# A change to a kernel

A Trainium2 kernel in raw Bass. Each change is traced through the code before it is run; then its result is given, and at the end why.

## The inputs

From the reference program:

~~~python
kernel_name = 'mk_seq_preln_d1_jaxref_r4_102af7'
~~~

The reference program's inputs, by name, type and shape:

~~~text
L0_attn_x: float32 [8, 512, 256]
L0_attn_qkv_w: float32 [768, 256]
L0_attn_out_w: float32 [256, 256]
L0_ffn_w1_w: float32 [1024, 256]
L0_ffn_w1_s: float32 [1024]
L0_ffn_w2_w: float32 [1024, 256]
L0_ffn_w2_s: float32 [1024]
L0_ffn_h1_w: float32 [1024, 1024]
L0_ffn_h1_s: float32 [1024]
L0_ffn_h2_w: float32 [1024, 1024]
L0_ffn_h2_s: float32 [1024]
L0_ffn_w3_w: float32 [256, 1024]
L0_ffn_w3_s: float32 [256]
~~~

## The kernel

This version passes the check below. Parts that the changes do not touch are left out, as marked.

~~~python
import concourse.bass as bass
from concourse import mybir
from contextlib import ExitStack
F32 = mybir.dt.float32
F32R = mybir.dt.float32r
U16 = mybir.dt.uint16
I32 = mybir.dt.int32
ALU = mybir.AluOpType
ACT = mybir.ActivationFunctionType
AX = mybir.AxisListType
P = 128
NB, SEQ, EMB = 8, 512, 256
HEADS, HD = 16, 16
HID = 1024
NT = SEQ // P
NF = EMB // P
NH = HID // P
HPT = P // HD
NGLOB = 4
SCALE = HD ** -0.5
LN_EPS = 1e-5
FAR_OFF = 3.0e38
UH = 4
UNITS = NT * HEADS // UH
GROUPS = HEADS // UH
LATER = UNITS - GROUPS
FAR = UNITS - 2 * GROUPS
KEYS = 2 * P
COLS = KEYS + NGLOB
SM_RING = 3
STAT_RING = 4
PARTS = 4
PAIRS = HEADS // 2
SPLIT_SCALE = (-SCALE, 1.0)
Q_PARTS, K_PARTS = (0, 0, 1, 1), (2, 3, 2, 3)
SAVES = PARTS
# ... lines 37 to 40 left out
HALF = SEQ // 2
STEPS = UNITS + NT
SLOTS, SLOT = NH, HID
H1_AT, H2_AT, DN_AT, UP_AT = 0, NH, 2 * NH, 2 * NH + 2
CHUNKS = UP_AT + 4
# ... lines 46 to 58 stand in the diff
        engine.wait_ge(semaphore, value)
def layer_kernel(nc, x, qkvT, outT, ffn_w, ffn_s, s3row, rope, mask, small, out):
# ... lines 61 to 65 left out
    W_UP, W_H1 = 0, 2 * NF * HID
    W_H2 = W_H1 + NH * HID
    W_DN = W_H2 + NH * HID
    def chunk_of_weights(n):
        if n < DN_AT:
            layer, m = divmod(n, NH)
            at = (W_H1, W_H2)[layer]
            return ffn_w[:, at:at + NH * HID].rearrange("p (k o) -> p k o", o=HID)[:, :, m * P:(m + 1) * P]
        if n < UP_AT:
            at = W_DN + (n - DN_AT) * SLOT
            return ffn_w[:, at:at + SLOT].rearrange("p (k o) -> p k o", o=P)
        m = 2 * (n - UP_AT)
        return ffn_w[:, W_UP:W_H1].rearrange("p (u o) -> p u o", o=HID)[:, :, m * P:(m + 2) * P]
    ctx = ExitStack()
    with ctx:
        def sem(name):
            return ctx.enter_context(nc.semaphore(name))
        base = (nc.sbuf_base + 31) // 32 * 32
        arena_bytes = (nc.sbuf_usable_end - base) // 32 * 32 - 64
        ctx.enter_context(nc.sbuf_tensor("arena", [P, arena_bytes // 4], F32))
        used = [base]
        def sb(name, shape, dt=F32, at=None):
            size = 4
            for n in shape[1:]:
                size *= n
            if at is None:
                at = used[0]
                used[0] = (at + size + 31) // 32 * 32
                assert used[0] <= base + arena_bytes, (name, used[0] - base, arena_bytes)
            return nc.alloc_sbuf_tensor_at(name, shape, dt, offset=at)
        W = sb("W", [P, SLOTS, SLOT], F32R)
# ... lines 97 to 99 left out
        b_at = used[0]
# ... lines 101 to 103 left out
        a_act = sb("a_act", [P, NH, SEQ], at=a_at + NH * SEQ * 4)
        b_sum = sb("b_sum", [P, NH, SEQ], at=b_at)
        b_act = sb("b_act", [P, NH, SEQ], at=b_at + NH * SEQ * 4)
        x2_hi = sb("x2_hi", [P, NF, SEQ], F32R, at=b_at)
# ... lines 108 to 117 stand in the diff
        rot = sb("rot", [P, 2, SEQ], at=x_at)
        x1 = sb("x1", [P, NT, EMB])
        y_at = used[0]
        y_acc = sb("y_acc", [P, NT, EMB])
# ... lines 122 to 124 left out
        xnT = sb("xnT", [P, NF, SEQ])
        q = sb("q", [P, NF, SEQ])
        k_at = used[0]
        k = sb("k", [P, NF, SEQ])
        xn2 = sb("xn2", [P, NT, EMB], at=k_at)
# ... lines 130 to 135 stand in the diff
        xnG = sb("xnG", [P, NF, HEADS, NGLOB])
# ... lines 137 to 152 left out
        ve2 = sb("ve2", [P, NT])
# ... lines 154 to 160 stand in the diff
        s3 = sb("s3", [P, EMB])
        cos_sin = sb("cos_sin", [P, 2, SEQ])
        msk = sb("msk", [P, 2, KEYS])
        consts = sb("consts", [P, small.shape[1]])
        vg_mask = sb("vg_mask", [HEADS * NGLOB, HEADS])
        at = 0
# ... lines 167 to 170 left out
        minus_half = consts[:, at:at + 1]
        at += 1
        assert at + UH * NGLOB + 4 * UH == small.shape[1]
        def unit_scores(n, lo=0, hi=KEYS):
            return Sm[:, n % SM_RING, :, lo:hi]
        bank = [ctx.enter_context(nc.psum_tensor(f"bank{i}", [P, 512], F32)) for i in range(8)]
# ... lines 177 to 190 stand in the diff
        x1_loaded = sem("x1_loaded")
        y_copied = sem("y_copied")
        y_stored = sem("y_stored")
        split_saved = [[sem(f"split_saved{f}{kind}") for kind in "qk"] for f in range(NF)]
# ... lines 195 to 197 left out
        low_added = sem("low_added")
        low_summed = sem("low_summed")
        low_found = sem("low_found")
        low_ready = sem("low_ready")
# ... lines 202 to 221 left out
        v_done = sem("v_done")
        v_kept = sem("v_kept")
# ... lines 224 to 263 left out
        down_done = sem("down_done")
# ... lines 265 to 271 stand in the diff
            return r + 2 < NB
# ... lines 273 to 276 left out
        def _(sp):
            def save_split(b, f, kind):
                sp.wait_ge(split_done, 2 * NF * b + 2 * f + kind + 1)
                if b >= 2:
                    if kind:
                        sp.wait_ge(k_stacked[f], 16 * (b - 1))
                    else:
                        sp.wait_ge(q_stacked[f], 32 * NT * (b - 1))
# ... lines 285 to 291 stand in the diff
                used = UNITS * b + GROUPS * (t - 1) + GROUPS // NF * (f + 1)
                wait(sp, s_done, 2 * used)
                pairs = slice(f * PAIRS // NF, (f + 1) * PAIRS // NF)
                for half in range(2):
                    rows = slice(half * PARTS * HD, (half + 1) * PARTS * HD)
                    sp.dma_start(Qs[rows, pairs, half, :].bitcast(F32),
                                 qk_scratch[b % 2][f][0].rearrange("s p c -> p s c")[rows, :, t * P:(t + 1) * P])\
                        .then_inc(q_stacked[f], 16)
            def load_keys(b, f):
                sp.wait_ge(split_saved[f][1], 16 * SAVES * (b + 1))
                wait(sp, s_done, HALVES * b)
                sp.dma_start(Ks[:, f * PAIRS // NF:(f + 1) * PAIRS // NF, :].bitcast(F32),
                             qk_scratch[b % 2][f][1].rearrange("s p c -> p s c")).then_inc(k_stacked[f], 16)
            def load_first_stacks(b):
                for f in range(NF):
                    load_queries(b, 0, f)
                    load_keys(b, f)
            def save_weights(n):
                src = chunk_of_weights(n)
                sp.dma_start(w_scratch[:, n * SLOT:(n + 1) * SLOT].rearrange("p (k o) -> p k o", o=src.shape[2]), src)\
                    .then_inc(scratch_written[n], 16)
            def load_weights(n, slot):
# ... lines 314 to 329 stand in the diff
            def load_x1(b):
# ... lines 331 to 338 left out
            def copy_x1(b):
                if b:
                    sp.wait_ge(y_stored, 16 * NT * b)
                else:
                    sp.wait_ge(low_summed, CHECKS + 1)
                sp.wait_ge(x1_added, NT * (b + 1))
# ... lines 345 to 350 stand in the diff
                    if r >= 0:
                        sp.wait_ge(deep_done, deep + n + 1)
                        if n < NH:
                            load_weights(H2_AT + n, n)
                        elif n - NH in DN_SLOTS:
                            load_weights(DN_AT + n - NH, n - NH)
                        elif r + 1 < NB:
                            if n - NH in UP_SLOTS:
# ... lines 359 to 394 stand in the diff
            for n in OTHERS[4:]:
                save_weights(n)
# ... lines 397 to 412 left out
        def _(pe):
            def misc_free(r, name):
                if r == -2:
# ... lines 416 to 422 stand in the diff
                    else:
                        before = (r - 1, "n3") if r >= 0 else (-2, "vg")
# ... lines 425 to 432 left out
                wait(pe, done, count)
            def ln1_transposes(r, half):
                b = r + 2
                misc_free(r, f"t{half}")
                for t in (2 * half, 2 * half + 1):
                    pe.wait_ge(xn1_done, NT * b + t + 1)
                    for f in range(NF):
                        mm = nc.tensor.transpose(MISC[:, f * 2 * P + t % 2 * P:f * 2 * P + (t % 2 + 1) * P],
                                                 x_in[:, t, f * P:(f + 1) * P], ident)
                mm.then_inc(ln1_turned, 1)
            def qk_projection(r, n):
                b, f, kind = r + 2, n // 2, n % 2
                if b:
                    misc_free(r, f"qk{n}")
                if n == 0:
                    pe.wait_ge(xnT_done, NF * (b + 1))
                col = kind * EMB + f * P
                for kk in range(NF):
                    mm = nc.tensor.matmul(qk_bank(b, n)[:, :], qkv_w[:, kk, col:col + P], xnT[:, kk, :],
                                          start=(kk == 0), stop=(kk == NF - 1))
                mm.then_inc(qk_done, 1)
            def global_scores(r):
# ... lines 455 to 457 left out
                for i in range(2):
                    for f in range(NF):
                        col = (i * NF + f) * HPT * NGLOB
# ... lines 461 to 475 stand in the diff
                b = r + 2
                misc_free(r, "vg")
                pe.wait_ge(xg_done, b + 1)
                for kk in range(NF):
                    mm = nc.tensor.matmul(MISC[0:HEADS * NGLOB, 0:EMB],
                                          xnG[:, kk, :, :].rearrange("p h j -> p (h j)"),
                                          qkv_w[:, kk, 2 * EMB:3 * EMB], start=(kk == 0), stop=(kk == NF - 1))
                mm.then_inc(vg_done, 1)
# ... lines 484 to 557 left out
            def out_projection(r, i):
# ... lines 559 to 561 left out
                for f in range(NF):
                    mm = nc.tensor.matmul(MISC[:, 0:EMB], featT[:, f, i * P:(i + 1) * P], out_w[:, f, :],
                                          start=(f == 0), stop=(f == NF - 1))
                mm.then_inc(o_done, 1)
            def ln2_transposes(r, i):
# ... lines 567 to 569 left out
                for f in range(NF):
                    mm = nc.tensor.transpose(MISC[:, f * P:(f + 1) * P], xn2[:, i, f * P:(f + 1) * P], ident)
                mm.then_inc(ln2_turned, 1)
            def gated_tile(r, s, general):
                half, m = s // NH, s % NH
                if s < 4:
                    if r:
# ... lines 577 to 582 stand in the diff
                    pe.wait_ge(x2lo_done, NT * r + NT // 2 * (half + 1))
                slot = UP_SLOTS[m // 2]
                if half == 0 and m % 2 == 0:
                    if r:
                        pe.wait_ge(w_loaded[slot], 16 * 3 * r)
                    elif m == 0:
                        pe.wait_ge(w_placed, SLOTS)
                cols = slice(half * HALF, (half + 1) * HALF)
                for u in range(2):
                    for kk in range(NF):
                        col = ((u * NF + kk) * 2 + m % 2) * P
                        lhsT = W[:, slot, col:col + P]
                        for part, h in enumerate((x2_hi, x2_lo)):
# ... lines 596 to 598 left out
                            mm = nc.tensor.matmul(bank[DOWN_BANKS[s % 4]][:, u * HALF:(u + 1) * HALF],
# ... lines 600 to 630 left out
            def down_tile(r, t, general):
# ... lines 632 to 638 left out
                if t == 0:
                    for slot in DN_SLOTS:
                        pe.wait_ge(w_loaded[slot], 16 * (3 * r + 2))
                for kk in range(NH):
                    if t == 0:
                        pe.wait_ge(deep_split, DEEP * r + NH + kk + 1)
                    rhs = W[:, kk // 4, kk % 4 * EMB:(kk % 4 + 1) * EMB]
                    for part, h in enumerate((a_hi, a_lo)):
# ... lines 647 to 649 left out
                        mm = nc.tensor.matmul(bank[DOWN_BANKS[t]][:, 0:EMB], lhsT,
                                              rhs.bitcast(F32) if general else rhs,
# ... lines 652 to 657 stand in the diff
                    scores(a, n)
                if with_f and n < DEEP:
                    deep_quarter(r, n, 0, general)
# ... lines 661 to 674 left out
                if with_f and n < DEEP:
# ... lines 676 to 686 stand in the diff
                        out_projection(r, i)
                    if n == 13:
# ... lines 689 to 699 stand in the diff
            ln1_transposes(-2, 1)
            pe.wait_ge(qkv_loaded, 16)
            for n in range(2 * NF):
                qk_projection(-2, n)
# ... lines 704 to 726 stand in the diff
                act.wait_ge(ln1_turned, NF * (r + 2) + half + 1)
                nc.scalar.copy(xnT[:, :, half * HALF:(half + 1) * HALF],
                               MISC[:, :].rearrange("p (f q) -> p f q", f=NF)).then_inc(xnT_done, 1)
# ... lines 730 to 737 stand in the diff
                if b:
                    act.wait_ge(pv_done, UNITS * b)
                else:
                    act.wait_ge(v_zeroed, 2)
                for t in range(NT):
# ... lines 743 to 749 stand in the diff
                act.wait_ge(s_free, HALVES * a + 2 * n + 2)
# ... lines 751 to 765 left out
            def keep_globals(a, i):
                act.wait_ge(glob_turned, 2 * a + i + 1)
                wait(act, pv_done, UNITS * a + (3 * GROUPS if i else 0))
                nc.scalar.copy(PgT[:, :], MISC[0:HEADS * NGLOB, 0:P]).then_inc(glob_kept, 1)
# ... lines 770 to 775 left out
            def keep_x2hi(a, i):
# ... lines 777 to 785 stand in the diff
                else:
                    act.wait_ge(late_seen, SLOTS - 1)
                    halves = seen[:, :].bitcast(U16)[:, 0:2 * SLOT:2]
                wait(act, low_summed, n)
                nc.scalar.activation(halves if n == CHECKS else junk[:, :], halves, ACT.Copy,
                                     accum_out=low_sum[:, n:n + 1]).then_inc(low_summed, 1)
            def gated(r):
                def up_hi(s):
                    half, m = s // NH, s % NH
                    cols = slice(half * HALF, (half + 1) * HALF)
                    act.wait_ge(mul_done, GATED * r + s + 1)
                    nc.scalar.copy(a_hi[:, m, cols], a_act[:, m, cols]).then_inc(uphi_done, 1)
# ... lines 798 to 807 left out
                up_hi(GATED - 1)
# ... lines 809 to 818 stand in the diff
                        if n == 14:
# ... lines 820 to 832 left out
                    if with_f and n % NH == 6 and n < 2 * NH:
# ... lines 834 to 852 stand in the diff
                gated(r)
                beside_attention(r)
        @block.vector
        def _(dve):
            def ln1_stats(b, t):
                if t == 0:
                    dve.wait_ge(x_loaded, 16 * (b + 1))
# ... lines 860 to 862 left out
            def ln1_apply(b, t):
                dve.wait_ge(rstd1_done, NT * b + t + 1)
                nc.vector.tensor_scalar(x_in[:, t, :], x_in[:, t, :], mv1[:, t, 0:1], rstd1[:, t:t + 1],
                                        ALU.subtract, ALU.mult).then_inc(xn1_done, 1)
            def rotary(b, n):
                dst = (q, k)[n % 2][:, n // 2, :]
                dve.wait_ge(qk_done, 2 * NF * b + n + 1)
                if n >= 2:
                    dve.wait_ge(rope_done, 2 * NF * b + n - 1)
                nc.vector.tensor_tensor(dst, qk_bank(b, n)[:, :], cos_sin[:, 0, :], ALU.mult).then_inc(cos_done, 1)
                nc.vector.stream_shuffle(rot[:, n % 2, :], qk_bank(b, n)[:, :], [p ^ 1 for p in range(32)])\
                    .then_inc(rot_done, 1)
# ... lines 875 to 882 stand in the diff
                nc.vector.tensor_tensor(
                    Kg[:, :, :, :], k[:, :, 0:NGLOB].unsqueeze(2).broadcast_to([P, NF, HPT, NGLOB]),
                    headmask.unsqueeze(1).unsqueeze(3).broadcast_to([P, NF, HPT, NGLOB]), ALU.mult).then_inc(kg_done, 1)
            def keep_global_scores(b):
                dve.wait_ge(g_done, b + 1)
                wait(dve, gs_current, b)
# ... lines 889 to 925 left out
            def inverse_sums(a, i):
                dve.wait_ge(exp_done, UNITS * a + GROUPS * (i + 1))
                wait(dve, rinv_spread, NT * a + i)
                nc.vector.reciprocal(rinv[:, :], rowsum[:, i % 2, :]).then_inc(rinv_done, 1)
# ... lines 930 to 935 stand in the diff
                dve.wait_ge(pv_done, UNITS * a + GROUPS * (i + 1))
                nc.vector.tensor_copy(inv_sum[:, :], bank[7][:, EMB:2 * EMB]).then_inc(inv_done, 1)
# ... lines 938 to 942 left out
            def residual(a, i):
# ... lines 944 to 946 left out
                nc.vector.tensor_tensor(x1[:, i, :], x1[:, i, :], MISC[:, 0:EMB], ALU.add).then_inc(x1_added, 1)
# ... lines 948 to 951 left out
            def ln2_apply(a, i):
                dve.wait_ge(rstd2_done, NT * a + i + 1)
                nc.vector.tensor_scalar(xn2[:, i, :], x1[:, i, :], mv2[:, i, 0:1], rstd2[:, i:i + 1],
                                        ALU.subtract, ALU.mult).then_inc(xn2_done, 1)
# ... lines 956 to 960 left out
            def keep_sum(r, n):
                layer, m = n // NH, n % NH
                dve.wait_ge(deep_done, DEEP * r + n + 1)
                nc.vector.tensor_scalar((b_sum, a_sum)[layer][:, m, :], bank[n % 2][:, :],
                                        scales[:, 2 + layer, m:m + 1], None, ALU.mult).then_inc(sum_kept, 1)
            def finish_y(r, t):
                ps = bank[DOWN_BANKS[t]][:, 0:EMB]
                dve.wait_ge(down_done, NT * r + t + 1)
                nc.vector.tensor_tensor(ps, ps, s3[:, :], ALU.mult).then_inc(down_scaled, 1)
# ... lines 970 to 972 left out
                nc.vector.tensor_tensor(y_acc[:, t, :], y_acc[:, t, :], ps, ALU.add).then_inc(y_done, 1)
# ... lines 974 to 991 stand in the diff
                    if s == 2:
                        ln2_apply(r, NT - 1)
                    dve.wait_ge(silu_done, GATED * r + s + 1)
                    nc.vector.scalar_tensor_tensor(a_act[:, m, half * HALF:(half + 1) * HALF],
                                                   bank[DOWN_BANKS[s % 4]][:, HALF:SEQ], scales[:, 1, m:m + 1],
                                                   silu[:, s % 4, :], ALU.mult, ALU.mult).then_inc(mul_done, 1)
                    if s == 2:
                        keep_x2lo(r, NT - 1)
# ... lines 1000 to 1010 stand in the diff
# ... lines 1011 to 1023 left out
                        if n == UNITS + 1:
                            ln2_apply(a, 2)
                        if n in (UNITS + 2, UNITS + 3):
                            keep_x2lo(a, n - UNITS - 1)
# ... lines 1028 to 1047 stand in the diff
                    finish_y(r, NT - 1)
                if with_q:
# ... lines 1050 to 1058 left out
            for n in range(2 * NF):
                rotary(0, n)
                if n:
                    split_lo(0, n - 1)
            global_keys(0)
            split_lo(0, 2 * NF - 1)
# ... lines 1065 to 1073 stand in the diff
        @block.gpsimd
        def _(pool):
            def rsqrt(b, t, mv, ve, rstd, stats, ve_done, done):
# ... lines 1077 to 1079 left out
                nc.gpsimd.tensor_tensor(rstd[:, t:t + 1], ve[:, t:t + 1], minus_half, ALU.pow).then_inc(done, 1)
# ... lines 1081 to 1088 left out
            def rotary(b, n):
                dst = (q, k)[n % 2][:, n // 2, :]
                pool.wait_ge(rot_done, 2 * NF * b + n + 1)
                nc.gpsimd.tensor_tensor(rot[:, n % 2, :], rot[:, n % 2, :], cos_sin[:, 1, :], ALU.mult)\
                    .then_inc(sin_done, 1)
                pool.wait_ge(sin_done, 2 * NF * b + n + 1)
                pool.wait_ge(cos_done, 2 * NF * b + n + 1)
                nc.gpsimd.tensor_tensor(dst, dst, rot[:, n % 2, :], ALU.add).then_inc(rope_done, 1)
# ... lines 1097 to 1116 left out
            def pack_global(a, n):
                i, g = n // GROUPS, n % GROUPS
                pool.wait_ge(exp_done, UNITS * a + n + 1)
                if g == 0:
                    wait(pool, glob_turned, 2 * (a - 1) + i - 1)
                nc.gpsimd.tensor_copy(Pg[:, i - 2, g // 2, :, g % 2, :], Sm[:, n % SM_RING, :, KEYS:COLS])\
                    .then_inc(pg_done, 1)
            def ln2(a, i):
                rsqrt(a, i, mv2, ve2, rstd2, mv2_done, ve2_done, rstd2_done)
                if i >= NT - 2:
                    return
                pool.wait_ge(rstd2_done, NT * a + i + 1)
                if i == 0 and a + 1 < NB:
                    pool.wait_ge(split_done, 2 * NF * (a + 2))
                    pool.wait_ge(kg_done, a + 2)
# ... lines 1132 to 1139 stand in the diff
                for m in range(*GELU_TILES[part]):
                    nc.gpsimd.tensor_tensor(lo[:, m, :], full[:, m, :], hi[:, m, :].bitcast(F32), ALU.subtract)\
                        .then_inc(deep_split, 1)
            def gated(r):
                ln2(r, NT - 1)
                for s in range(GATED):
                    half, m = s // NH, s % NH
                    cols = slice(half * HALF, (half + 1) * HALF)
                    pool.wait_ge(uphi_done, GATED * r + s + 1)
                    nc.gpsimd.tensor_tensor(a_lo[:, m, cols], a_act[:, m, cols], a_hi[:, m, cols].bitcast(F32),
                                            ALU.subtract).then_inc(up_split, 1)
# ... lines 1151 to 1156 stand in the diff
                    if with_a:
                        if 2 * GROUPS <= n + 1 < UNITS:
                            place_global(a, n + 1)
                        if (i := tile_at(n, 5)) is not None:
# ... lines 1161 to 1172 stand in the diff
                        deep_lo(r, n // NH, 1)
                    if with_a and 2 * GROUPS <= n - 1 < UNITS:
                        pack_global(a, n - 1)
                    if with_q and n == UNITS:
                        take_global_scores(b)
# ... lines 1178 to 1181 left out
            for half in range(2):
                rows = slice((1 - half) * PARTS * HD, (2 - half) * PARTS * HD)
                wait(pool, q_zeroed, half)
                nc.gpsimd.memset(Qs[rows, :, half, :].bitcast(F32), 0.0).then_inc(q_zeroed, 1)
# ... lines 1186 to 1189 left out
            pool.wait_ge(rope_loaded, 16)
# ... lines 1191 to 1197 stand in the diff
                gated(r)
                beside_attention(r)
# ... lines 1200 to 1208 left out
def masks(np):
    qi, kj = np.arange(P)[:, None], np.arange(P)[None, :]
    before, own = np.where(kj >= qi, 0.0, FAR_OFF), np.where(kj <= qi, 0.0, FAR_OFF)
# ... lines 1212 to 1215 left out
    minus_half = np.full((P, 1), -0.5, np.float32)
    pick = np.zeros((P, UH * NGLOB), np.float32)
    pick[:NGLOB] = np.tile(np.eye(NGLOB, dtype=np.float32), (1, UH))
    vg = np.zeros((P, 2, UH, 2), np.float32)
# ... lines 1220 to 1232 left out
    order = (heads[:, None] * HD + np.arange(HD)[None, :]).reshape(-1)
    qkv = given["L0_attn_qkv_w"]
    qkv = np.concatenate([qkv[:2 * EMB], qkv[2 * EMB:][order]], 0)
    ffn_w = np.concatenate([tiled(given[f"L0_ffn_{n}_w"].T).reshape(P, -1) for n in ("w1", "w2", "h1", "h2", "w3")], 1)
# ... lines 1237 to 1252 left out
~~~

## The check

Each version is built for the chip and then run in the instruction-level simulator with its race detector on. The run must end, and the outputs must be finite and agree with the reference within bounds. A version can fail by a data race, a semaphore race, a deadlock, NaN or inf, wrong values, a read of memory that it has not written, or a refusal by the build. The simulator fills memory that was never written with NaN and refuses most reads of bytes that still belong to an earlier tile.

## Change 1, to the kernel above

~~~diff
--- before.py
+++ after.py
@@ -46,13 +46,15 @@
 DN_SLOTS, UP_SLOTS = (0, 1), (2, 3, 4, 5)
 FIRST = {0: H1_AT, 1: H1_AT + 1, 2: UP_AT, 3: UP_AT + 1, 4: UP_AT + 2, 5: UP_AT + 3, 6: H1_AT + 6, 7: H1_AT + 7}
 OTHERS = [n for n in range(CHUNKS) if n not in FIRST.values()]
-EARLY = 6
-CHECKS = (SLOTS + EARLY) // 2
+CHECKS = (SLOTS + 6) // 2
+SHIFT, KNOWN = 3, UNITS
 DOWN_BANKS = (2, 3, 0, 1)
 GELU_TILES = ((0, 4), (4, 6), (6, 7), (7, 8))
 BEFORE = ("t0", "t1", "gs", "vg")
 ROUND = ("t0", "t1", "qk0", "qk1", "qk2", "qk3", "o0", "gs", "o1", "pg0", "o2", "n0", "pg1", "n1", "n2", "o3",
          "vg", "n3")
+OPENING = ("t0", "t1", "qk0", "qk1", "o0", "qk2", "qk3", "gs", "o1", "pg0", "o2", "n0", "pg1", "n1", "n2", "o3",
+           "vg", "n3")
 LN1_STEPS, QK_STEP, GS_STEP = (1, 2), 3, 8
 def wait(engine, semaphore, value):
     if value > 0:
@@ -108,10 +110,11 @@
         x2_lo = sb("x2_lo", [P, NF, SEQ], F32R, at=b_at + NF * SEQ * 4)
         silu = sb("silu", [P, 4, HALF], at=b_at + 2 * NF * SEQ * 4)
         stage_a = sb("stage_a", [P, SLOTS, SLOT], at=a_at)
-        stage_b = sb("stage_b", [P, EARLY, SLOT], at=b_at + 2 * NF * SEQ * 4)
+        stage_b = sb("stage_b", [P, 6, SLOT], at=b_at + 2 * NF * SEQ * 4)
         Ks = sb("Ks", [P, PAIRS, SEQ], F32R)
         Qs = sb("Qs", [P, PAIRS, 2, P], F32R)
         Sm = sb("Sm", [P, SM_RING, UH, COLS])
+        pt_at = used[0]
         PT = sb("PT", [P, 2, 2, UH, P])
         x_at = used[0]
         x_in = sb("x_in", [P, NT, EMB])
@@ -130,6 +133,7 @@
         v_even = sb("v_even", [P, NT, EMB])
         v_odd = sb("v_odd", [P, NT, EMB])
         split = sb("split", [P, 4, SEQ], F32R)
+        split_first = sb("split_first", [P, 4, SEQ], F32R, at=pt_at)
         inv_sum = sb("inv_sum", [P, EMB])
         rinv_wide = sb("rinv_wide", [P, HEADS, HD])
         Vg = sb("Vg", [HEADS * NGLOB, EMB])
@@ -154,7 +158,7 @@
         rstd2 = sb("rstd2", [P, NT])
         low_sum = sb("low_sum", [P, CHECKS + 1])
         low_all = sb("low_all", [P, 1])
-        low_int = sb("low_int", [1, 1], I32)
+        exact_int = sb("exact_int", [1, 1], I32)
         qkv_w = sb("qkv_w", [P, NF, 3 * EMB])
         out_w = sb("out_w", [P, NF, EMB])
         scales = sb("scales", [P, 4, NH])
@@ -177,14 +181,23 @@
         MISC = bank[6]
         def qk_bank(b, n):
             return MISC if b else bank[n]
+        def v_bank(b, t):
+            if b == 1:
+                return bank[t // 2][:, t % 2 * EMB:(t % 2 + 1) * EMB]
+            return bank[4 + t % 2][:, 0:EMB]
+        def parts_of(b, f):
+            return split_first if (b, f) == (0, 1) else split
         consts_loaded = sem("consts_loaded")
         qkv_loaded = sem("qkv_loaded")
         rope_loaded = sem("rope_loaded")
+        msk_loaded = sem("msk_loaded")
         attn_loaded = sem("attn_loaded")
         scratch_written = [sem(f"scratch_written{n}") for n in range(CHUNKS)]
         w_loaded = [sem(f"w_loaded{n}") for n in range(SLOTS)]
-        stage_loaded = [sem(f"stage_loaded{n}") for n in range(CHECKS)]
-        late_loaded = [sem(f"late_loaded{n}") for n in range(SLOTS)]
+        h1_staged = [sem(f"h1_staged{n}") for n in range(2)]
+        up_staged = sem("up_staged")
+        dn_staged = sem("dn_staged")
+        h2_staged = [sem(f"h2_staged{n}") for n in range(NH // 2)]
         w_placed = sem("w_placed")
         late_seen = sem("late_seen")
         x_loaded = sem("x_loaded")
@@ -265,7 +278,7 @@
         down_scaled = sem("down_scaled")
         y_done = sem("y_done")
         block = ctx.enter_context(nc.Block())
-        N_CONST = 4
+        N_CONST = 3
         def has_a(r):
             return r + 1 < NB
         def has_q(r):
@@ -285,7 +298,7 @@
                 rows = qk_scratch[b % 2][f][kind].rearrange("s (e a d) c -> a s e d c", e=2, a=PARTS)
                 for part, source in enumerate((Q_PARTS, K_PARTS)[kind]):
                     sp.dma_start(rows[part].rearrange("s e d c -> (s e) d c"),
-                                 split[:, source, :].bitcast(F32)).then_inc(split_saved[f][kind], 16)
+                                 parts_of(b, f)[:, source, :].bitcast(F32)).then_inc(split_saved[f][kind], 16)
             def load_queries(b, t, f):
                 if t == 0:
                     sp.wait_ge(split_saved[f][0], 16 * SAVES * (b + 1))
@@ -314,16 +327,6 @@
                 sp.wait_ge(scratch_written[n], 16)
                 sp.dma_start(W[:, slot, :].bitcast(F32), w_scratch[:, n * SLOT:(n + 1) * SLOT])\
                     .then_inc(w_loaded[slot], 16)
-            def stage_weights(j):
-                src = chunk_of_weights(FIRST[j] if j < SLOTS else OTHERS[j - SLOTS])
-                dst = stage_a[:, j, :] if j < SLOTS else stage_b[:, j - SLOTS, :]
-                sp.dma_start(dst.rearrange("p (k o) -> p k o", o=src.shape[2]), src).then_inc(stage_loaded[j // 2], 16)
-            def stage_late(j):
-                sp.wait_ge(low_summed, j // 2 + 1)
-                sp.wait_ge(w_placed, j + 1)
-                src = chunk_of_weights(OTHERS[EARLY + j])
-                sp.dma_start(stage_a[:, j, :].rearrange("p (k o) -> p k o", o=src.shape[2]), src)\
-                    .then_inc(late_loaded[j], 16)
             def load_x(b):
                 wait(sp, rope_done, 2 * NF * b)
                 sp.dma_start(x_in[:, :, :], x_v[b]).then_inc(x_loaded, 16)
@@ -345,6 +348,7 @@
                 sp.dma_start(y_acc[:, :, :], x1[:, :, :]).then_inc(y_copied, 16)
             def beside_attention(r):
                 deep = max(r, 0) * DEEP
+                shift = 0 if r >= 0 else SHIFT
                 for n in range(UNITS):
                     if has_a(r) and n % 2 and n < LATER:
                         load_queries(r + 1, n // GROUPS + 1, n % GROUPS // 2)
@@ -359,36 +363,39 @@
                                 load_weights(UP_AT + UP_SLOTS.index(n - NH), n - NH)
                             else:
                                 load_weights(H1_AT + n - NH, n - NH)
-                    if r == -1:
-                        if n < SLOTS:
-                            stage_late(n)
-                        elif n < SLOTS + 4:
-                            save_weights(OTHERS[n - SLOTS])
                     if r == 0 and 4 <= n < 4 + SLOTS:
                         save_weights(FIRST[n - 4])
-                    if has_q(r):
+                    if r >= 0 and has_q(r):
                         if n in (4, 5, 6, 7):
                             save_split(r + 2, (n - 4) // 2, n % 2)
                         if n == 8 and r + 3 < NB:
                             load_x(r + 3)
+                    if r == -1:
+                        if n in (9, 11, 12, 13):
+                            save_split(1, n // 12, int(n in (11, 13)))
+                        if n == 12:
+                            load_x(2)
+                        if n >= 14:
+                            save_weights(OTHERS[2 * n - 28])
+                            save_weights(OTHERS[2 * n - 27])
                 if has_q(r):
                     load_first_stacks(r + 2)
             sp.dma_start(x_in[:, :, :], x_v[0]).then_inc(x_loaded, 16)
             sp.dma_start(consts[:, :], small).then_inc(consts_loaded, 16)
             sp.dma_start(qkv_w[:, :, :], qkvT).then_inc(qkv_loaded, 16)
             sp.dma_start(cos_sin[:, :, :], rope).then_inc(rope_loaded, 16)
-            for j in range(SLOTS):
-                stage_weights(j)
-            sp.dma_start(msk[:, :, :], mask).then_inc(attn_loaded, 16)
+            sp.dma_start(msk[:, :, :], mask).then_inc(msk_loaded, 16)
+            for kind in range(2):
+                save_split(0, 0, kind)
+            save_split(0, 1, 0)
+            load_queries(0, 0, 0)
+            load_keys(0, 0)
+            save_split(0, 1, 1)
+            load_queries(0, 0, 1)
+            load_keys(0, 1)
             sp.dma_start(out_w[:, :, :], outT).then_inc(attn_loaded, 16)
             sp.dma_start(scales[:, :, :], ffn_s).then_inc(attn_loaded, 16)
             sp.dma_start(s3[:, :], s3row.broadcast_to([P, EMB])).then_inc(attn_loaded, 16)
-            for j in range(SLOTS, SLOTS + EARLY):
-                stage_weights(j)
-            for f in range(NF):
-                for kind in range(2):
-                    save_split(0, f, kind)
-            load_first_stacks(0)
             load_x(1)
             load_x1(0)
             beside_attention(-1)
@@ -416,7 +423,7 @@
                     order, n = BEFORE, BEFORE.index(name)
                     before = (r, order[n - 1]) if n else None
                 else:
-                    order = [u for u in ROUND if has_q(r) or u[0] in "opn"]
+                    order = [u for u in (ROUND if r >= 0 else OPENING) if has_q(r) or u[0] in "opn"]
                     n = order.index(name)
                     if n:
                         before = (r, order[n - 1])
@@ -461,15 +468,18 @@
                         mm = nc.tensor.matmul(MISC[:, col:col + HPT * NGLOB], q[:, f, (i + 2) * P:(i + 3) * P],
                                               Kg[:, f, :, :].rearrange("p h j -> p (h j)"), start=True, stop=True)
                 mm.then_inc(g_done, 1)
-            def v_projection(r):
+            def v_projection(r, tiles=range(NT)):
                 b = r + 2
-                for t in range(NT):
-                    if t < 2:
+                for t in tiles:
+                    if b == 1:
+                        if t == 0:
+                            pe.wait_ge(low_ready, 1)
+                    elif t < 2:
                         wait(pe, (prev_kept, cur_kept)[t], (LATER, UNITS)[t] * (b - 1))
                     else:
                         pe.wait_ge(v_kept, 2 * NT * b + 2 * (t - 1))
                     for kk in range(NF):
-                        mm = nc.tensor.matmul(bank[4 + t % 2][:, 0:EMB], xnT[:, kk, t * P:(t + 1) * P],
+                        mm = nc.tensor.matmul(v_bank(b, t), xnT[:, kk, t * P:(t + 1) * P],
                                               qkv_w[:, kk, 2 * EMB:3 * EMB], start=(kk == 0), stop=(kk == NF - 1))
                     mm.then_inc(v_done, 1)
             def values_of_first(r):
@@ -577,6 +587,8 @@
                         pe.wait_ge(y_done, NT * (r - 1) + s + 1)
                     elif s == 0:
                         pe.wait_ge(s_free, HALVES)
+                    elif s == 2:
+                        pe.wait_ge(v_kept, 2 * NT * 2)
                 else:
                     pe.wait_ge(mul_done, GATED * r + s - 3)
                 if m == 0:
@@ -652,6 +664,7 @@
                                               start=(kk == 0 and part == 0), stop=(kk == NH - 1 and part == 1))
                 mm.then_inc(down_done, 1)
             def step(r, n, general):
+                nq = n if r >= 0 else n - SHIFT
                 a, with_a, with_q, with_f = r + 1, has_a(r), has_q(r), r >= 0
                 t, u = n - T_LAG, n - PV_LAG
                 if with_a and n < UNITS:
@@ -676,11 +689,11 @@
                     deep_quarter(r, n, 3, general)
                 if with_f and n >= DEEP:
                     down_tile(r, n - DEEP, general)
-                if with_q and n in LN1_STEPS:
-                    ln1_transposes(r, n - LN1_STEPS[0])
-                if with_q and 0 <= n - QK_STEP < 2 * NF:
-                    qk_projection(r, n - QK_STEP)
-                if with_q and n == GS_STEP:
+                if with_q and nq in LN1_STEPS:
+                    ln1_transposes(r, nq - LN1_STEPS[0])
+                if with_q and 0 <= nq - QK_STEP < 2 * NF:
+                    qk_projection(r, nq - QK_STEP)
+                if with_q and nq == GS_STEP:
                     global_scores(r)
                 if with_a:
                     if (i := tile_at(n, 7)) is not None:
@@ -689,11 +702,14 @@
                         turn_globals(r, 0)
                     if n in (UNITS + 1, UNITS + 2):
                         ln2_transposes(r, n - UNITS)
-            def beside_attention(r, general):
-                for n in range(STEPS):
+            def beside_attention(r, general, first=0):
+                for n in range(first, STEPS):
                     step(r, n, general)
+                    if r == -1 and n >= UNITS:
+                        v_projection(r, [n - UNITS])
                 if has_q(r):
-                    v_projection(r)
+                    if r >= 0:
+                        v_projection(r)
                     values_of_first(r)
             pe.wait_ge(consts_loaded, 16)
             ln1_transposes(-2, 0)
@@ -704,23 +720,26 @@
             v_projection(-2)
             global_scores(-2)
             values_of_first(-2)
-            beside_attention(-1, False)
-            pe.wait_ge(low_found, 1)
-            nc.tensor.matmul(bank[0][0:1, 0:1], low_all[:, :], minus_half, start=True, stop=True)\
-                .then_inc(low_added, 1)
+            for n in range(KNOWN):
+                if n == KNOWN - 1:
+                    pe.wait_ge(low_found, 1)
+                    nc.tensor.matmul(bank[0][0:1, 0:1], low_all[:, :], minus_half, start=True, stop=True)\
+                        .then_inc(low_added, 1)
+                step(-1, n, False)
             pe.wait_ge(low_ready, 1)
-            low_bits = pe.value_load(low_int[0:1, 0:1], min_val=0, max_val=1)
+            exact = pe.value_load(exact_int[0:1, 0:1], min_val=0, max_val=1)
             def rounds(general):
+                beside_attention(-1, general, KNOWN)
                 for r in range(NB):
                     for s in range(GATED):
                         if s == 3:
                             ln2_transposes(r - 1, NT - 1)
                         gated_tile(r, s, general)
                     beside_attention(r, general)
-            with pe.If(low_bits):
+            with pe.If(exact):
+                rounds(False)
+            with pe.Else():
                 rounds(True)
-            with pe.Else():
-                rounds(False)
         @block.scalar
         def _(act):
             def keep_xnT(r, half):
@@ -730,8 +749,11 @@
             def split_hi(r, n):
                 b, f, kind = r + 2, n // 2, n % 2
                 act.wait_ge(rope_done, 2 * NF * b + n + 1)
-                wait(act, split_saved[1 - f][kind], 16 * SAVES * (b + f))
-                nc.scalar.activation(split[:, 2 * kind, :], (q, k)[kind][:, f, :], ACT.Copy,
+                if (b, f) == (1, 0):
+                    act.wait_ge(split_saved[0][kind], 16 * SAVES)
+                elif b:
+                    act.wait_ge(split_saved[1 - f][kind], 16 * SAVES * (b + f))
+                nc.scalar.activation(parts_of(b, f)[:, 2 * kind, :], (q, k)[kind][:, f, :], ACT.Copy,
                                      scale=SPLIT_SCALE[kind]).then_inc(qkhi_done, 1)
             def keep_v(r):
                 b = r + 2
@@ -743,7 +765,7 @@
                     act.wait_ge(v_done, NT * b + t + 1)
                     for unit, v in enumerate((v_even, v_odd)):
                         half = lambda tile: tile.rearrange("p (c u d) -> p c u d", u=2, d=HD)[:, :, unit, :]
-                        nc.scalar.copy(half(v[:, t, :]), half(bank[4 + t % 2][:, 0:EMB])).then_inc(v_kept, 1)
+                        nc.scalar.copy(half(v[:, t, :]), half(v_bank(b, t))).then_inc(v_kept, 1)
             def exponentials(a, n):
                 i, g, r = n // GROUPS, n % GROUPS, n % STAT_RING
                 c0, c1 = (0 if i else P), (COLS if i > 1 else KEYS)
@@ -777,9 +799,28 @@
                 act.wait_ge(ln2_turned, NT * a + i + 1)
                 nc.scalar.copy(x2_hi[:, :, i * P:(i + 1) * P],
                                MISC[:, 0:EMB].rearrange("p (f q) -> p f q", f=NF)).then_inc(x2hi_done, 1)
+            def stage_later(n):
+                if n == 0:
+                    act.dma_start(stage_b[:, 0:4, :].rearrange("p s c -> p (s c)"), ffn_w[:, W_UP:W_H1])\
+                        .then_inc(up_staged, 16)
+                if n == 1:
+                    act.dma_start(stage_b[:, 4:6, :].rearrange("p s c -> p (s c)"), ffn_w[:, W_DN:W_DN + 2 * SLOT])\
+                        .then_inc(dn_staged, 16)
+                if 2 <= n < 2 + NH // 2:
+                    j = n - 2
+                    if j == 0:
+                        act.wait_ge(low_summed, SLOTS // 2)
+                        act.wait_ge(w_placed, 4)
+                    act.dma_start(stage_a[:, 2 * j:2 * j + 2, :].rearrange("p s c -> p (s c)"),
+                                  ffn_w[:, W_H2 + 2 * j * SLOT:W_H2 + 2 * (j + 1) * SLOT]).then_inc(h2_staged[j], 16)
             def check_weights(n):
                 if n < CHECKS:
-                    act.wait_ge(stage_loaded[n], 32)
+                    if n % 2 == 0 and n < 4:
+                        act.wait_ge(h1_staged[n // 2], 16)
+                    elif n == 4:
+                        act.wait_ge(up_staged, 16)
+                    elif n == 6:
+                        act.wait_ge(dn_staged, 16)
                     words = stage_a[:, 2 * n:2 * n + 2, :] if n < SLOTS // 2 else stage_b[:, 2 * n - SLOTS:2 * n - SLOTS + 2, :]
                     words = words.rearrange("p s c -> p (s c)").bitcast(U16)
                     halves = words[:, 0:4 * SLOT:2]
@@ -809,10 +850,13 @@
             def beside_attention(r):
                 a, with_a, with_q, with_f = r + 1, has_a(r), has_q(r), r >= 0
                 for n in range(STEPS):
-                    if with_q and n - 1 in LN1_STEPS:
-                        keep_xnT(r, n - 1 - LN1_STEPS[0])
-                    if with_q and 0 <= n - QK_STEP - 2 < 2 * NF:
-                        split_hi(r, n - QK_STEP - 2)
+                    nq = n if r >= 0 else n - SHIFT
+                    if r == -1:
+                        stage_later(n)
+                    if with_q and nq - 1 in LN1_STEPS:
+                        keep_xnT(r, nq - 1 - LN1_STEPS[0])
+                    if with_q and 0 <= nq - QK_STEP - 2 < 2 * NF:
+                        split_hi(r, nq - QK_STEP - 2)
                     if with_f and n in (NH, 2 * NH):
                         gelu(r, n // NH - 1, 3)
                     if with_a:
@@ -834,19 +878,27 @@
                         gelu(r, n // NH, 1)
                     if with_f and n % NH == 7 and n < 2 * NH:
                         gelu(r, n // NH, 2)
-                    if r == -1 and n == UNITS:
+                    if r == -1 and n in (4, 5, 6):
+                        check_weights(n)
+                    if r == -1 and n == 13:
                         check_weights(CHECKS)
                 if with_q:
                     keep_v(r)
+            act.wait_ge(x_loaded, 16)
+            for n in range(2):
+                act.dma_start(stage_a[:, 4 * n:4 * n + 4, :].rearrange("p s c -> p (s c)"),
+                              ffn_w[:, W_H1 + 4 * n * SLOT:W_H1 + 4 * (n + 1) * SLOT]).then_inc(h1_staged[n], 16)
             keep_xnT(-2, 0)
             keep_xnT(-2, 1)
-            for n in range(2 * NF):
-                split_hi(-2, n)
-                if n:
-                    check_weights(n - 1)
+            split_hi(-2, 0)
+            split_hi(-2, 1)
+            check_weights(0)
+            split_hi(-2, 2)
+            check_weights(1)
+            split_hi(-2, 3)
             keep_v(-2)
-            for n in range(2 * NF - 1, CHECKS):
-                check_weights(n)
+            check_weights(2)
+            check_weights(3)
             act.wait_ge(attn_loaded, 16 * N_CONST)
             beside_attention(-1)
             for r in range(NB):
@@ -875,8 +927,8 @@
             def split_lo(b, n):
                 f, kind = n // 2, n % 2
                 dve.wait_ge(qkhi_done, 2 * NF * b + n + 1)
-                nc.vector.scalar_tensor_tensor(split[:, 2 * kind + 1, :], (q, k)[kind][:, f, :], SPLIT_SCALE[kind],
-                                               split[:, 2 * kind, :].bitcast(F32), ALU.mult, ALU.subtract)\
+                nc.vector.scalar_tensor_tensor(parts_of(b, f)[:, 2 * kind + 1, :], (q, k)[kind][:, f, :],
+                                               SPLIT_SCALE[kind], parts_of(b, f)[:, 2 * kind, :].bitcast(F32), ALU.mult, ALU.subtract)\
                     .then_inc(split_done, 1)
             def global_keys(b):
                 dve.wait_ge(rope_done, 2 * NF * (b + 1))
@@ -930,6 +982,9 @@
             def keep_cur(a, n):
                 dve.wait_ge(cur_turned, UNITS * a + n + 1)
                 wait(dve, pv_done, UNITS * a + n - 1)
+                if a == 0 and n == 0:
+                    for kind in range(2):
+                        dve.wait_ge(split_saved[1][kind], 16 * SAVES)
                 nc.vector.tensor_copy(PT[:, n % 2, 1, :, :].rearrange("p c q -> p (c q)"), bank[5][:, :])\
                     .then_inc(cur_kept, 1)
             def keep_heads(a, i):
@@ -974,18 +1029,20 @@
             def look_at_late(j):
                 if j == 1:
                     dve.wait_ge(low_summed, CHECKS)
-                    dve.wait_ge(late_loaded[0], 16)
+                    dve.wait_ge(h2_staged[0], 16)
                 else:
                     dve.wait_ge(late_seen, j - 1)
-                dve.wait_ge(late_loaded[j], 16)
+                    if j % 2 == 0:
+                        dve.wait_ge(h2_staged[j // 2], 16)
                 words = [stage_a[:, i, :].bitcast(I32) for i in (0, j)]
                 nc.vector.tensor_tensor(seen[:, :], words[0] if j == 1 else seen[:, :], words[1], ALU.bitwise_or)\
                     .then_inc(late_seen, 1)
             def low_bits():
                 dve.wait_ge(low_summed, CHECKS + 1)
                 nc.vector.tensor_reduce(low_all[:, :], low_sum[:, :], AX.X, ALU.max).then_inc(low_found, 1)
+            def no_low_bits():
                 dve.wait_ge(low_added, 1)
-                nc.vector.tensor_scalar(low_int[:, :], bank[0][0:1, 0:1], 0.0, None, ALU.is_lt).then_inc(low_ready, 1)
+                nc.vector.tensor_scalar(exact_int[:, :], bank[0][0:1, 0:1], 0.0, None, ALU.is_ge).then_inc(low_ready, 1)
             def gated(r):
                 for s in range(GATED):
                     half, m = s // NH, s % NH
@@ -1000,11 +1057,14 @@
             def beside_attention(r):
                 a, b, with_a, with_q, with_f = r + 1, r + 2, has_a(r), has_q(r), r >= 0
                 for n in range(STEPS):
+                    nq = n if r >= 0 else n - SHIFT
+                    if r == -1 and n == 14:
+                        low_bits()
                     if with_f and 0 <= n - 1 < DEEP:
                         keep_sum(r, n - 1)
-                    if with_q and 0 <= n - QK_STEP - 1 < 2 * NF:
-                        rotary(b, n - QK_STEP - 1)
-                    if with_q and n == GS_STEP + 1:
+                    if with_q and 0 <= nq - QK_STEP - 1 < 2 * NF:
+                        rotary(b, nq - QK_STEP - 1)
+                    if with_q and nq == GS_STEP + 1:
                         keep_global_scores(b)
                     if with_a:
                         if (i := tile_at(n, 7)) is not None:
@@ -1028,20 +1088,22 @@
                     if with_f and 0 <= n - DEEP - 1 < NT:
                         finish_y(r, n - DEEP - 1)
                     if with_q:
-                        if n == 0:
+                        if nq == 0:
                             for t in range(NT):
                                 ln1_stats(b, t)
-                        if n == 1:
+                        if nq == 1:
                             for t in range(NT):
                                 ln1_apply(b, t)
-                        if 0 <= n - QK_STEP - 2 < 2 * NF:
-                            split_lo(b, n - QK_STEP - 2)
-                        if n == GS_STEP:
+                        if 0 <= nq - QK_STEP - 2 < 2 * NF:
+                            split_lo(b, nq - QK_STEP - 2)
+                        if nq == GS_STEP:
                             global_keys(b)
                         if n == UNITS:
                             take_global_min(b)
-                    if r == -1 and 1 <= n - 4 < SLOTS:
-                        look_at_late(n - 4)
+                    if r == -1 and 1 <= n - 5 < SLOTS:
+                        look_at_late(n - 5)
+                    if r == -1 and n == KNOWN - 1:
+                        no_low_bits()
                 if with_a:
                     residual(a, NT - 1)
                 if with_f:
@@ -1065,9 +1127,9 @@
             keep_global_scores(0)
             take_global_min(0)
             keep_vg(0)
+            dve.wait_ge(msk_loaded, 16)
             dve.wait_ge(attn_loaded, 16 * N_CONST)
             beside_attention(-1)
-            low_bits()
             for r in range(NB):
                 gated(r)
                 beside_attention(r)
@@ -1132,8 +1194,15 @@
                 nc.gpsimd.tensor_scalar(xn2[:, i, :], x1[:, i, :], mv2[:, i, 0:1], rstd2[:, i:i + 1],
                                         ALU.subtract, ALU.mult).then_inc(xn2_done, 1)
             def place_weights(slot):
-                pool.wait_ge(stage_loaded[slot // 2], 32)
-                nc.gpsimd.tensor_copy(W[:, slot, :], stage_a[:, slot, :]).then_inc(w_placed, 1)
+                if slot in UP_SLOTS:
+                    pool.wait_ge(up_staged, 16)
+                    j = UP_SLOTS.index(slot)
+                    src = stage_b[:, 0:4, j * 2 * P:(j + 1) * 2 * P]
+                else:
+                    for n in range(2):
+                        pool.wait_ge(h1_staged[n], 16)
+                    src = stage_a[:, :, slot * P:(slot + 1) * P]
+                nc.gpsimd.tensor_copy(W[:, slot, :].rearrange("p (k o) -> p k o", o=src.shape[2]), src).then_inc(w_placed, 1)
             def deep_lo(r, layer, part):
                 hi, lo, full = ((b_hi, b_lo, b_act), (a_hi, a_lo, a_act))[layer]
                 pool.wait_ge(gelu_done, 2 * len(GELU_TILES) * r + len(GELU_TILES) * layer + part + 1)
@@ -1151,6 +1220,9 @@
             def beside_attention(r):
                 a, b, with_a, with_q, with_f = r + 1, r + 2, has_a(r), has_q(r), r >= 0
                 for n in range(STEPS):
+                    nq = n if r >= 0 else n - SHIFT
+                    if r == -1 and n in (4, 5, 6, 7):
+                        place_weights(UP_SLOTS[n - 4])
                     if with_f and n in (NH, 2 * NH):
                         deep_lo(r, n // NH - 1, 2)
                         deep_lo(r, n // NH - 1, 3)
@@ -1161,12 +1233,12 @@
                             spread_rinv(a, i)
                         if n < UNITS + 1 and (i := tile_at(n, 8)) is not None:
                             ln2(a, i)
-                    if with_q and n == 0:
+                    if with_q and nq == 0:
                         ln1(b)
-                    if with_q and n == QK_STEP:
+                    if with_q and nq == QK_STEP:
                         spread_first(b)
-                    if with_q and 0 <= n - QK_STEP - 1 < 2 * NF:
-                        rotary(b, n - QK_STEP - 1)
+                    if with_q and 0 <= nq - QK_STEP - 1 < 2 * NF:
+                        rotary(b, nq - QK_STEP - 1)
                     if with_f and n % NH == 5 and n < 2 * NH:
                         deep_lo(r, n // NH, 0)
                     if with_f and n % NH == 6 and n < 2 * NH:
@@ -1191,7 +1263,8 @@
             for n in range(2 * NF):
                 rotary(0, n)
             for slot in range(SLOTS):
-                place_weights(slot)
+                if slot not in UP_SLOTS:
+                    place_weights(slot)
             take_global_scores(0)
             beside_attention(-1)
             for r in range(NB):
~~~

### Trace

1. Hunks in order.
- Constants: EARLY goes, CHECKS stays (8+6)//2 = 7, SHIFT = 3, KNOWN = 16, and the MISC order OPENING is new.
- SBUF: `split_first` at `pt_at` over PT; `low_int` becomes `exact_int`.
- Helpers and semaphores: `v_bank` (b = 1 uses banks 0 and 1, two tiles each), `parts_of`, `msk_loaded`, `h1_staged`, `up_staged`, `dn_staged`, `h2_staged`. N_CONST goes from 4 to 3.
- SP: staging is removed, save and load are reordered, and r = -1 has its own save_split, load_x and save_weights steps.
- PE: v_projection takes tiles, gated s == 2 gains a wait, b = 1 work moves 3 steps later, the low-bit matmul moves before step 15, and the If is inverted.
- ACT: split_hi waits, `stage_later`, checks moved, own DMAs.
- DVE: parts_of, a wait in keep_cur, look_at_late, low_bits split in two, shifted steps.
- Pool: place_weights reads new layouts; `nq = n - SHIFT` governs ln1, spread_first and rotary.

2. Aliasing of `split_first`. PT is 2·2·4·128·4 = 8192 B and `split_first` is 4·512·4 = 8192 B, so it ends at x_at. Could PT be written before the saves finish? keep_cur(0,0) waits `split_saved[1][kind]` at 16·4 = 64 for both kinds, and later keep_cur calls follow it on DVE. The writer of the PT prev half is not printed. For split_hi(b=1, f=0), `split` was last used by (0,0), whose saves reach 64 on `split_saved[0][kind]`; that is the wait given. For (1,1) the wait is 64·2 on `split_saved[0]`, saved by SP at n = 9 and 11. Counts agree.

3. Weight staging. H1 lands as [k, o] rows: `h1_staged[n]` covers stage_a rows 4n..4n+3. Slot 0 reads `stage_a[:, :, 0:128]`, shape [P,8,128], into W viewed with o = 128, which is the H1_AT chunk; slot 7 reads columns 896:1024. UP fills stage_b 0:4, and slot 2 takes columns 0:256, shape [P,4,256], matching chunk UP_AT. DN fills 4:6. stage_b starts at b_at + 8192 and is 24576 B, ending at b_at + 32768, the end of b_act. All 22 chunks are examined: 8 H1, 4 UP, 2 DN, 8 H2.

4. Does the H2 load overwrite H1 too soon? stage_later(2) waits `low_summed` 4 (checks 0 to 3) and `w_placed` 4 (slots 0, 1, 6, 7). Those are exactly the stage_a readers. Pool gets there because h1_staged is issued by ACT before the opening. This closes.

5. Low-bit chain: look_at_late j = 1..7 runs at DVE n = 6..12. j = 1 waits `low_summed` 7, supplied by ACT checks 4, 5, 6 at n = 4, 5, 6. ACT check 7 at n = 13 waits `late_seen` 7, DVE at 14 waits `low_summed` 8, PE before step 15 waits `low_found`, and DVE at the end of 15 gives low_ready. No low bits gives -0.0, `is_ge` 0.0 is 1, and rounds(False) runs: same meaning as before.

6. Constants: three DMAs raise attn_loaded to 48 = 16·3, and msk_loaded is waited by DVE. save_weights at n = 14 and 15 takes OTHERS[0..3], and the tail takes OTHERS[4:]. None is doubled.

7. Banks 0 and 1 for v of b = 1. Tile 0 waits low_ready, and gated s == 2 waits v_kept 16 = 2·4·2. But tiles 2 and 3 share bank 1: ACT reads columns 0:256 once v_done is 7, and PE writes 256:512 for tile 3 with no v_kept wait. The Trainium skill's PSUM page says engines must be kept apart by bank and quadrant, so this pair is unordered at bank level, though the bytes are disjoint. It is a possible conflict at the end of r = -1.

8. Shifted steps at r = -1, a = 0, b = 1.
- Pool: ln1 at n = 3; rotary(1, n-SHIFT-QK_STEP-1) at n = 7, 8, 9, 10.
- ACT: keep_xnT at 5, 6; split_hi at 8, 9, 10, 11.
- DVE: rotary at 7..10, split_lo at 8..11, global_keys at 11.
- PE: transposes at 4, 5; qk at 6..9; gs at 11.

Before the change Pool rotary was at 4..7, split_lo at 5..8 and global_keys at 8. Which unshifted work waits on these?

9. Pool's unshifted ln2: `if n < UNITS + 1 and (i := tile_at(n, 8)) is not None: ln2(a, i)`. `tile_at` itself is left out, but its first step can be read off. PE's out_projection uses `tile_at(n, 7)`, and OPENING places "o0" after "qk1" (step 7) and before "qk2" (step 8). So tile_at(7) is 0, and "o1" after "gs" at 11 fits 4i+7. Hence offset 8 gives tile 0 at n = 8.

10. Pool at n = 8, ln2(0, 0): since i == 0 and a + 1 < NB, it runs `pool.wait_ge(split_done, 2 * NF * (a + 2))`, value 8, and `pool.wait_ge(kg_done, a + 2)`, value 2. These guard k, because xn2 lies at k_at.

By then Pool has issued the four rotaries of b = 0 and rotary(1,0) at n = 7, so rope_done can be at most 5. Within step 8, ln2 stands before rotary(1,1), and rotary(1,3) is at n = 10.

11. Can another engine raise split_done to 8? split_lo(1,3) waits qkhi_done 8; split_hi(1,3) waits `rope_done` 2·2·1+3+1 = 8. rope_done is raised only by Pool's rotary, `nc.gpsimd.tensor_tensor(dst, dst, rot...)`. global_keys(1) likewise waits rope_done 8 before kg_done reaches 2. Pool's queue is strict FIFO by the Trainium skill's TensorE page, and the waits stand in its own instruction stream, so rotary(1,1) never starts. split_done stops at 5 at most.

12. Is the cycle cut by a changed line? The diff touches neither the waits in ln2 nor the ln2 step condition. In the earlier version the same waits at n = 8 followed all four rotaries (4..7), with split_lo and global_keys due at DVE step 8, so they were satisfiable. The new shift alone puts rotaries 1 to 3 behind them.

13. Weighing: the Pool cycle holds on every schedule, in the first pass beside attention at step 8. The bank 1 overlap of step 7 lies after step 18, which is never reached. The forecast is a hang: Pool waits for split_done 8 and kg_done 2, while ACT and DVE wait for rope_done from Pool.

Verdict before the run: it deadlocks (chance of passing: 4 in 100).

### Result

The version deadlocked.

~~~text
DeadlockException: Deadlock detected!
simulate(): machine quiescent with 14 timeline(s) still parked — deadlock:
  Core 0: ACT waits for PL, PL waits for DVE, DVE waits for ACT.
  The program has branches, so an instruction said to be still to come may never run.
  Core 0: ACT is stuck at I-17296 (EventSemaphore, just before kernel.py:756): rope_done (Sem173) is 5 and must be >= 6. PL I-22361 (TensorTensor, kernel.py:1158) would add 1, but comes 4 instructions after I-22355, where PL is stuck; 26 more instructions would add to it.
  Core 0: PL is stuck at I-22355 (EventSemaphore, just before kernel.py:1194): split_done (Sem175) is 5 and must be >= 8. DVE I-19568 (TensorScalarPtr, kernel.py:930) would add 1, but DVE is stuck at it; 26 more instructions would add to it.
  Core 0: DVE is stuck at I-19568 (TensorScalarPtr, kernel.py:930): qkhi_done (Sem174) is 5 and must be >= 6. ACT I-17297 (Activation, kernel.py:756) would add 1, but comes 1 instruction after I-17296, where ACT is stuck; 26 more instructions would add to it.
  Core 0: PE is 
~~~

## Trying a fix

Steps 10 and 11 found this fault. Pool is stuck before kernel.py:1194 in `ln2(0, 0)`, with split_done (Sem175) at 5 of 8; ACT's rope_done (Sem173) and DVE's qkhi_done (Sem174) are each at 5 of 6. The PE line is cut. The tile-0 call must follow `rotary(1, 3)`.

~~~diff
--- before.py
+++ after.py
@@ -1232,5 +1232,5 @@
                         if (i := tile_at(n, 5)) is not None:
                             spread_rinv(a, i)
-                        if n < UNITS + 1 and (i := tile_at(n, 8)) is not None:
+                        if n < UNITS + 1 and (i := tile_at(n, 8)) is not None and (r >= 0 or i):
                             ln2(a, i)
                     if with_q and nq == 0:
@@ -1246,4 +1246,6 @@
                     if with_a and 2 * GROUPS <= n - 1 < UNITS:
                         pack_global(a, n - 1)
+                    if r == -1 and n == GS_STEP + SHIFT:
+                        ln2(a, 0)
                     if with_q and n == UNITS:
                         take_global_scores(b)
~~~

At r = -1, `ln2(0, 0)` now runs at the end of Pool's step 11, behind `rotary(1, 3)` of step 10 and `pack_global(0, 10)`. DVE can then reach split_done 8 and kg_done 2, and both guards of k stay. Tile 1 still follows at step 12, so the counts keep their order. Left-out waits on MISC or the Sm ring, and the shared v banks 0 and 1 late in the round, could still hide a second fault. Chance of passing: 82 in 100.

The patched version failed with a data race.

~~~text
PsumBankConflict: PSUM bank conflict (core 0): PE WRITE(bank1) and the earlier Activation READ(bank1) both use PSUM bank 1, partitions 0-31, and nothing orders them: the earlier instruction is Activation instruction #123 and engine PE is only synchronized with Activation instructions through #117. Two engines may not access one 2048-byte PSUM bank within the same 32-partition quadrant at the same time, reads included and whether or not their bytes overlap (here partitions 0-127 on Activation and 0-127 on PE): the bank is one single-ported RAM per partition and the hardware does not arbitrate. On trn2 the NEFF runs to completion and NRT reports TRAINIUM_NC_ERROR_TYPE_PSUM_COLLISION (NRT_EXEC_COMPLETED_WITH_ERR, code 1004), a colliding read can return corrupted data and a colliding Activation or DVE write is mostly dropped; measured for every pairing of a PE write, an Activation read or write and a DVE read or write in one block, clean across quadrants and across banks. Order the two with a semaphore wait, or put them on different banks. (neuron-cc's scheduler fences such pairs, in a p
~~~

### A second try, on top of the first

The first fault is gone, and one it hid now shows, the bank 1 overlap of step 7. `v_bank` puts tiles 2 and 3 of b = 1 in `bank[1]`. `keep_v` reads tile 2 once v_done is 7, while PE writes tile 3 after step 19 with no wait on that read; it is likely that Activation #123 is the second tile-2 copy and #117 the last instruction before `keep_v`. The message ends inside its remark on neuron-cc. A repair must order write and read, or put them on different banks. A v_kept wait before tile 3 would work only if ACT could reach `keep_v` by then, and for tile 1 at step 17 it could not. So the reader waits for both tiles of its bank: v_done 6 for tiles 0 and 1, 8 for tiles 2 and 3.

~~~diff
--- before.py
+++ after.py
@@ -763,5 +763,5 @@
                     act.wait_ge(v_zeroed, 2)
                 for t in range(NT):
-                    act.wait_ge(v_done, NT * b + t + 1)
+                    act.wait_ge(v_done, NT * b + (t // 2 * 2 + 2 if b == 1 else t + 1))
                     for unit, v in enumerate((v_even, v_odd)):
                         half = lambda tile: tile.rearrange("p (c u d) -> p c u d", u=2, d=HD)[:, :, unit, :]
~~~

For b = 1 each pair's reads now follow both writes in its bank, and gated s == 2 already waits for all v_kept before banks 0 and 1 are written again. PE raises v_done to 8 without needing `keep_v`, so no cycle arises; other rounds keep their waits and use banks 4 and 5. The remaining risk is a third fault in the first gated round or round 0, which no run has yet passed through. Chance of passing: 80 in 100.

The patched version passed the check.

The check passes, so both repairs hold together in the simulator; the patched version was not run on a chip. It cures both faults. It gives up the early `rsqrt` of tile 0: within `ln2(0, 0)` only the waits on `split_done` and `kg_done`, and the write of `xn2` behind them, must follow `rotary(1, 3)`. ACT's copies of a pair's first tile now start only after the pair's second matmul. No run tested bank 0's wait alone; the reading of #117 and #123 guessed at left-out lines, and the claim that ACT could not reach `keep_v` by tile 1 rests partly on left-out lines too.

## Why change 1 failed

The rule for the deadlock comes from the code: a wait must not stand, on its own queue, ahead of work that its count depends on, even where that work leads to the increment through other engines. Before the change Pool's four rotaries stood at n = 4 to 7, ahead of the waits at n = 8. The Trainium skill's TensorE page gives GpSimdE a strict FIFO, so a chip would hang too (not run).

The rule for the second fault is bank safety: two engines' accesses to one PSUM bank and quadrant need an order even where their bytes are disjoint. Before the change `keep_v` read `bank[4 + t % 2]`, so neighbouring tiles had different banks, and the `v_kept` wait came before a bank was written again. The change puts two tiles of b = 1 in one bank and drops that wait. By the Trainium skill's PSUM page a chip does not arbitrate such a collision and can return wrong data (not run).

The trace in hindsight. The forecast of a hang was right, and steps 9 to 11 decided it. Step 9 inferred the left-out `tile_at` from the order in OPENING, and the message bears out its result for tile 0.

Step 7 called its overlap only a possible conflict. The second run, which got past the deadlock, stopped on a bank 1 conflict between a PE write and an ACT read, so that was a real fault too. Step 7 names tiles 2 and 3; tiles 0 and 1 share bank 0 in the same way, and no run reported that pair. The patched version makes ACT wait for both tiles of either bank. It keeps the lines of steps 2 to 6, and the passing run shows no fault in them.

To carry over. When part of an engine's loop is shifted to later steps, list the unshifted calls on the same queue and check that none waits for a count that the shifted work must still produce, directly or through other engines. When two tiles are packed into the same quadrants of one PSUM bank, order another engine's reads of the first against the write of the second.
